# Trip count of the shared node-phase pipeline loop and how many of its last trips are unrolled

A Trainium2 kernel in raw Bass, reviewed for correctness before it was run.

## The reference

~~~python
import numpy as np
import jax
import jax.numpy as jnp
def _softmax(x, axis=-1):
    return jax.nn.softmax(x, axis=axis)
def _gelu(x):
    return jax.nn.gelu(x, approximate=True)
def _silu(x):
    return jax.nn.silu(x)
def _sigmoid(x):
    return jax.nn.sigmoid(x)
def _layernorm(x, axis=-1, eps=1e-05):
    m = jnp.mean(x, axis=axis, keepdims=True)
    v = jnp.var(x, axis=axis, keepdims=True)
    return (x - m) / jnp.sqrt(v + eps)
def _scatter_add(tgt, idx, src, axis=0):
    return tgt.at[idx].add(src)
def _segment_sum(src, seg, n):
    return jax.ops.segment_sum(src, seg, n)
kernel_name = 'mk_gnn_preln_d1_gnn_r64_b369c9'
def setup_inputs(seed: int=0):
    np.random.seed(seed)
    _w = jnp.asarray
    def _rec_inputs():
        import jax
        import jax.numpy as jnp
        _gk = jax.random.key(seed)
        x = -2.321e-05 + 0.0625 * jax.random.normal(jax.random.fold_in(_gk, 1), (50000, 256), jnp.float32)
        src = jax.random.randint(jax.random.fold_in(_gk, 2), (12500,), 0, 50000, jnp.int32)
        dst = jnp.minimum((50000 * jax.random.uniform(jax.random.fold_in(_gk, 3), (12500,)) ** 2.0).astype(jnp.int32), 49999)
        _o = jnp.argsort(dst, stable=True)
        src = src[_o]
        dst = dst[_o]
        edge_type_240 = jax.random.randint(jax.random.fold_in(_gk, 12), (12500,), 0, 240, jnp.int32)
        edge_weight = jax.random.uniform(jax.random.fold_in(_gk, 13), (12500,), jnp.float32, 0.0, 0.999994)
        return (x, src, dst, edge_type_240, edge_weight)
    x, src, dst, edge_type_240, edge_weight = _rec_inputs()
    def _L0_gnn_setup():
        import jax, jax.numpy as jnp
        import numpy as np
        N = 50000
        R = 240
        D = 256
        B = 10
        E = 5000
        RATE = 0.1
        LN_EPS = 1e-05
        def _time_decay(etimes, current_time):
            td = jnp.maximum(current_time - etimes, 0.0)
            td = td / (td.max() + 1e-08)
            return jnp.exp(-RATE * td)[:, None]
        def _rgcn_layer(h, basis, comp, loop_w, bias, src, dst, etypes, enorm):
            hsrc = h[src]
            coef = comp[etypes]
            msg = jnp.zeros_like(hsrc)
            for b in range(basis.shape[0]):
                msg = msg + coef[:, b:b + 1] * (hsrc @ basis[b])
            msg = msg * enorm
            agg = jax.ops.segment_sum(msg, dst, num_segments=h.shape[0])
            return agg + bias + h @ loop_w
        key = jax.random.key(seed)
        ks = jax.random.split(key, 16)
        s = 1.0 / np.sqrt(D)
        return {'entity_emb': jax.random.normal(ks[0], (N, D), jnp.float32) * s, 'basis1': jax.random.normal(ks[1], (B, D, D), jnp.float32) * s, 'comp1': jax.random.normal(ks[2], (R, B), jnp.float32) * 0.3, 'loop_w1': jax.random.normal(ks[3], (D, D), jnp.float32) * s, 'bias1': jnp.zeros((D,), jnp.float32), 'basis2': jax.random.normal(ks[4], (B, D, D), jnp.float32) * s, 'comp2': jax.random.normal(ks[5], (R, B), jnp.float32) * 0.3, 'loop_w2': jax.random.normal(ks[6], (D, D), jnp.float32) * s, 'bias2': jnp.zeros((D,), jnp.float32), 'ln_g': jnp.ones((D,), jnp.float32), 'ln_b': jnp.zeros((D,), jnp.float32), 'etimes': jax.random.uniform(ks[7], (E,), jnp.float32), 'current_time': jnp.float32(1.0), 'src': jax.random.randint(ks[8], (E,), 0, N), 'dst': jax.random.randint(ks[9], (E,), 0, N), 'etypes': jax.random.randint(ks[10], (E,), 0, R)}
    _L0_gnn_all = _L0_gnn_setup()
    _L0_gnn_in = {k: v for k, v in _L0_gnn_all.items() if k in ('basis1', 'comp1', 'loop_w1', 'bias1', 'basis2', 'comp2', 'loop_w2', 'bias2', 'ln_g', 'ln_b', 'current_time')}
    del _L0_gnn_all
    return {'x': x, 'src': src, 'dst': dst, 'edge_type_240': edge_type_240, 'edge_weight': edge_weight, 'L0_gnn_basis1': _L0_gnn_in['basis1'], 'L0_gnn_comp1': _L0_gnn_in['comp1'], 'L0_gnn_loop_w1': _L0_gnn_in['loop_w1'], 'L0_gnn_bias1': _L0_gnn_in['bias1'], 'L0_gnn_basis2': _L0_gnn_in['basis2'], 'L0_gnn_comp2': _L0_gnn_in['comp2'], 'L0_gnn_loop_w2': _L0_gnn_in['loop_w2'], 'L0_gnn_bias2': _L0_gnn_in['bias2'], 'L0_gnn_ln_g': _L0_gnn_in['ln_g'], 'L0_gnn_ln_b': _L0_gnn_in['ln_b'], 'L0_gnn_current_time': _L0_gnn_in['current_time']}
def reference(x, src, dst, edge_type_240, edge_weight, L0_gnn_basis1, L0_gnn_comp1, L0_gnn_loop_w1, L0_gnn_bias1, L0_gnn_basis2, L0_gnn_comp2, L0_gnn_loop_w2, L0_gnn_bias2, L0_gnn_ln_g, L0_gnn_ln_b, L0_gnn_current_time):
    import jax
    import jax.numpy as jnp
    def _L0_gnn_ref(entity_emb, basis1, comp1, loop_w1, bias1, basis2, comp2, loop_w2, bias2, ln_g, ln_b, etimes, current_time, src, dst, etypes):
        import jax, jax.numpy as jnp
        import numpy as np
        N = 50000
        R = 240
        D = 256
        B = 10
        E = 5000
        RATE = 0.1
        LN_EPS = 1e-05
        def _time_decay(etimes, current_time):
            td = jnp.maximum(current_time - etimes, 0.0)
            td = td / (td.max() + 1e-08)
            return jnp.exp(-RATE * td)[:, None]
        def _rgcn_layer(h, basis, comp, loop_w, bias, src, dst, etypes, enorm):
            hsrc = h[src]
            coef = comp[etypes]
            msg = jnp.zeros_like(hsrc)
            for b in range(basis.shape[0]):
                msg = msg + coef[:, b:b + 1] * (hsrc @ basis[b])
            msg = msg * enorm
            agg = jax.ops.segment_sum(msg, dst, num_segments=h.shape[0])
            return agg + bias + h @ loop_w
        enorm = _time_decay(etimes, current_time)
        h_init = entity_emb
        h = h_init
        h = jax.nn.relu(_rgcn_layer(h, basis1, comp1, loop_w1, bias1, src, dst, etypes, enorm))
        h = jax.nn.relu(_rgcn_layer(h, basis2, comp2, loop_w2, bias2, src, dst, etypes, enorm))
        h = h + h_init
        mu = h.mean(-1, keepdims=True)
        var = ((h - mu) ** 2).mean(-1, keepdims=True)
        return (h - mu) * jax.lax.rsqrt(var + LN_EPS) * ln_g + ln_b
    h = jnp.maximum(_layernorm(x, axis=-1), 0.0)
    x = x + _L0_gnn_ref(h, L0_gnn_basis1, L0_gnn_comp1, L0_gnn_loop_w1, L0_gnn_bias1, L0_gnn_basis2, L0_gnn_comp2, L0_gnn_loop_w2, L0_gnn_bias2, L0_gnn_ln_g, L0_gnn_ln_b, edge_weight, L0_gnn_current_time, src, dst, edge_type_240)
    return x
_drawn_inputs = setup_inputs
def setup_inputs(seed=0):
    import zlib
    import numpy as np
    out = dict(_drawn_inputs(seed))
    spreads = {'L0_gnn_bias1': (0.0, 0.1),
     'L0_gnn_bias2': (0.0, 0.1),
     'L0_gnn_ln_g': (1.0, 0.2),
     'L0_gnn_ln_b': (0.0, 0.1)}
    factors = {}
    for name, (base, spread) in spreads.items():
        noise = np.random.default_rng([zlib.crc32(name.encode()), seed]).standard_normal(out[name].shape)
        drawn = base * np.exp(spread * noise) if base else spread * noise
        out[name] = jnp.asarray(drawn.astype(out[name].dtype))
    for name, factor in factors.items():
        out[name] = (out[name] * factor).astype(out[name].dtype)
    return out
~~~

## The kernel before

This version deadlocked:

~~~text
DeadlockException: Deadlock detected!
simulate(): machine quiescent with 5 timeline(s) still parked — deadlock:
  core 0 I-8384: parked on SemWait { wait: SyncWait { sync_type: semaphore, id: 211, ant_name: Some("c_out1"), wait_mode: sem_ge_imm, wait_value: Some(784), wait_reg: None }, receive_overhead_ns: 0 }
  core 0 I-8390: parked on SemWait { wait: SyncWait { sync_type: semaphore, id: 97, ant_name: Some("barrier_Pool_Activation_PE_DVE_SP_release"), wait_mode: sem_ge_imm, wait_value: Some(1), wait_reg: None }, receive_overhead_ns: 4 }
  core 0 I-8392: parked on SemWait { wait: SyncWait { sync_type: semaphore, id: 97, ant_name: Some("barrier_Pool_Activation_PE_DVE_SP_release"), wait_mode: sem_ge_imm, wait_value: Some(1), wait_reg: None }, receive_overhead_ns: 12 }
  core 0 I-8394: parked on SemWait { wait: SyncWait { sync_type: semaphore, id: 97, ant_name: Some("barrier_Pool_Activation_PE_DVE_SP_release"), wait_mode: sem_ge_imm, wait_value: Some(1), wait_reg: None }, receive_overhead_ns: 11 }
  core 0 I-8398: parked on SemWait { wait: SyncWait { sync_type: semaphore, id: 96, ant_name: Some("barrier_Pool_Activation_PE_DVE_SP_gather"), wait_mode: sem_ge_imm, wait_value: Some(4), wait_reg: None }, receive_overhead_ns: 8 }
  The program has branches, so an instruction said to be still to come may never run.
[cut]
~~~

Parts that the change does not touch are left out, as marked.

~~~python
from contextlib import ExitStack
import concourse.bass as bass
from concourse import mybir
ALU = mybir.AluOpType
ACT = mybir.ActivationFunctionType
AX = mybir.AxisListType
F32 = mybir.dt.float32
F32R = mybir.dt.float32r
I32 = mybir.dt.int32
RMAX = bass.bass_isa.ReduceOp.max
P = 128
LN_EPS = 1e-5
RATE = 0.1
def rgcn_kernel(nc, x, src, dst, edge_type, edge_time, basis1, comp1, loop_w1, bias1,
                basis2, comp2, loop_w2, bias2, ln_g, ln_b, current_time, out):
    N, D = x.shape
    E = src.shape[0]
    R, B = comp1.shape
    KH = D // P
    ET = -(-E // P)
    FULL = E // ET
    REST = E - FULL * ET
    TG = 4
    GR = TG * P
    NG = -(-N // GR)
    NQ = NG * TG // 2
    W2 = 2 * D
    NBK = B * D // W2
    CH = 2 * (NBK - 1)
    TA = 8
    TE = 4
    XS = 4
    assert KH == 2 and W2 == 512 and B == 2 * NBK and NG % 2 == 0 and ET % 2 == 0
    assert FULL == P - 1 and E - FULL * ET > 0
    pre1 = nc.dram_tensor("pre1", (N + P, D), F32, kind="Internal").ap()
    agg2 = nc.dram_tensor("agg2", (N + P, D), F32, kind="Internal").ap()
    def base(g):
        return N - GR if isinstance(g, int) and g == NG - 1 else g * GR
    def rows(t, g):
        return t[bass.ds(base(g), GR), :].rearrange("(p j) d -> p (j d)", p=P)
    with ExitStack() as ctx:
        def sb(name, shape, dt=F32):
            return ctx.enter_context(nc.sbuf_tensor(name, shape, dt))
        def sem(name):
            return ctx.enter_context(nc.semaphore(name))
        ident = sb("ident", [P, P])
        tril = sb("tril", [P, P])
        ones_rows = sb("ones_rows", [P, P], F32R)
        bias_rows = sb("bias_rows", [P, W2], F32R)
        bias_raw = sb("bias_raw", [2, D])
        bias_hi = sb("bias_hi", [2, D])
        bias_hr = sb("bias_hr", [2, D], F32R)
        bias_lo = sb("bias_lo", [2, D])
        agg_init = sb("agg_init", [P, TG, D])
        zero_row = sb("zero_row", [P, D])
        g_bc = sb("g_bc", [P, 2, D])
        b_bc = sb("b_bc", [P, 2, D])
        eps = sb("eps", [P, 1])
        basis_raw = sb("basis_raw", [P, KH, B * D])
        basis_hi = sb("basis_hi", [P, KH, B * D], F32R)
        basis_lo = sb("basis_lo", [P, KH, B * D], F32R)
        loop_raw = sb("loop_raw", [P, 2, KH, D])
        loop_hi = sb("loop_hi", [P, 2, KH, D], F32R)
        loop_lo = sb("loop_lo", [P, 2, KH, D], F32R)
        src_i = sb("src_i", [P, ET], I32)
        type_i = sb("type_i", [P, ET], I32)
        dst_i = sb("dst_i", [P, ET], I32)
        src_type = sb("src_type", [P, ET, 2], I32)
        dst_f = sb("dst_f", [P, ET])
        spare = sb("spare", [P, ET])
        dst_row = sb("dst_row", [P, P, ET], I32)
        etime = sb("etime", [P, ET])
        ctime = sb("ctime", [P, 1])
        decay = sb("decay", [P, ET])
        tmax = sb("tmax", [P, 4])
        rstd = sb("rstd", [P, NG * TG])
        nmr = sb("nmr", [P, NG * TG])
        xg = sb("xg", [P, XS, TG * D])
        zg = sb("zg", [P, 2, TG * D])
        og = sb("og", [P, 2, TG * D])
        ag = sb("ag", [P, 2, TG * D])
        hi = sb("hi", [P, 2, W2], F32R)
        lo = sb("lo", [P, 2, W2], F32R)
        st = sb("st", [P, 4, 6])
        mv = sb("mv", [P, 2, TG, 2])
        std = sb("std", [P, 2, TG])
        xe = sb("xe", [P, TE, D])
        ids = sb("ids", [P, TE, 2], I32)
        cr = sb("cr", [P, TE, B])
        cw = sb("cw", [P, 2, B])
        acc = sb("acc", [P, 2, 2, D])
        msg = sb("msg", [P, 2, D])
        same = sb("same", [P, 2, P])
        junk = sb("junk", [P, P])
        dup = sb("dup", [P, 2])
        magg = sb("magg", [P, 2, D])
        sidx = sb("sidx", [P, 2, 1], I32)
        est = sb("est", [P, 6])
        emv = sb("emv", [P, 2])
        estd = sb("estd", [P, 1])
        enr = sb("enr", [P, 2])
        spot = dst_row[:, :, :].rearrange("q p t -> q (p t)").bitcast(F32)
        def carve(at, n):
            return spot[:, at * W2:(at + n) * W2].rearrange("p (s w) -> p s w", w=W2)
        h0, v, y, yg, xb = carve(0, 2), carve(2, 2), carve(4, 2), carve(6, 2), carve(8, 4)
        cst = sb("cst", [P, 2, 6])
        cmv = sb("cmv", [P, 2, 2, 2])
        cstd = sb("cstd", [P, 2, 2])
        cnr = sb("cnr", [P, 2, 2, 2])
        psT = [ctx.enter_context(nc.psum_tensor(f"psT{i}", [P, W2], F32)) for i in range(2)]
        psM = [ctx.enter_context(nc.psum_tensor(f"psM{i}", [P, W2], F32)) for i in range(NBK)]
        psS = ctx.enter_context(nc.psum_tensor("psS", [P, W2], F32))
        s_w = sem("s_w")
        s_pool_go = sem("s_pool_go")
        s_dve_go = sem("s_dve_go")
        s_small = sem("s_small")
        s_edges = sem("s_edges")
        s_clear = sem("s_clear")
        s_const = sem("s_const")
        s_pool = sem("s_pool")
        s_loop_hi = sem("s_loop_hi")
        s_loop_lo = sem("s_loop_lo")
        s_bias = sem("s_bias")
        s_bias_hi = sem("s_bias_hi")
        s_basis_raw = sem("s_basis_raw")
        s_basis_hi = [sem(f"s_basis_hi{l}") for l in range(2)]
        s_basis_lo = [sem(f"s_basis_lo{l}") for l in range(2)]
        s_td = sem("s_td")
        s_tmax = sem("s_tmax")
        s_exp = sem("s_exp")
        s_dst = sem("s_dst")
        s_dummy = sem("s_dummy")
        s_agg_init = sem("s_agg_init")
        s_agg = sem("s_agg")
        a_x = [sem(f"a_x{i}") for i in range(XS)]
        a_st = sem("a_st")
        a_mv = sem("a_mv")
        a_std = sem("a_std")
        a_rstd = sem("a_rstd")
        a_nmr = sem("a_nmr")
        a_zd = sem("a_zd")
        a_za = sem("a_za")
        a_tr = sem("a_tr")
        a_hi = sem("a_hi")
        a_lo = sem("a_lo")
        a_mm = sem("a_mm")
        a_ev = sem("a_ev")
        a_out = [sem(f"a_out{i}") for i in range(2)]
        names = ["ids", "stat", "mv", "std", "rstd", "nmr", "z", "tr", "hi", "lo", "mm", "cw", "init", "comb",
                 "msg", "same", "dup", "dupc", "sidx", "smm", "magg", "scat"]
        e = [{n: sem(f"e{l}_{n}") for n in names} for l in range(2)]
        for l in range(2):
            e[l]["row"] = [sem(f"e{l}_row{i}") for i in range(TE)]
            e[l]["coef"] = [sem(f"e{l}_coef{i}") for i in range(TE)]
        c_p = [sem(f"c_p{i}") for i in range(2)]
        c_x = [sem(f"c_x{i}") for i in range(XS)]
        c_a = [sem(f"c_a{i}") for i in range(2)]
        c_out = [sem(f"c_out{i}") for i in range(2)]
        c_tr = sem("c_tr")
        c_hi = sem("c_hi")
        c_lo = sem("c_lo")
        c_mm = sem("c_mm")
        c_h0 = sem("c_h0")
        c_v = sem("c_v")
        c_st = sem("c_st")
        c_mv = sem("c_mv")
        c_std = sem("c_std")
        c_rstd = sem("c_rstd")
        c_nmr = sem("c_nmr")
        c_y = sem("c_y")
        c_yg = sem("c_yg")
        c_xb = sem("c_xb")
        c_o = sem("c_o")
        def after(eng, s, count):
            if not isinstance(count, int) or count > 0:
                eng.wait_ge(s, count)
        def ran(i, n):
            return not isinstance(i, int) or 0 <= i < n
        def looped(eng, first, trips, late, body):
            for it in range(first, 1):
                body(it)
            with eng.Fori(1, trips - late) as it:
                body(it)
            for it in range(trips - late, trips):
                body(it)
        def node_loop(eng, body):
            looped(eng, -1, NQ // TA + 1, 2, body)
        def edge_loop(eng, body):
            looped(eng, -1, ET // TE + 1, 2, body)
        block = ctx.enter_context(nc.Block())
        def flat(v):
            return v.rearrange("(a n) -> a n", a=1)
        @block.sync
        def _(sp):
            sp.dma_start(loop_raw[:, 0], loop_w1.rearrange("(k p) n -> p k n", p=P)).then_inc(s_w, 16)
            sp.dma_start(loop_raw[:, 1], loop_w2.rearrange("(k p) n -> p k n", p=P)).then_inc(s_w, 16)
            for r in range(2):
                sp.dma_start(bias_raw[r:r + 1, :], flat(bias1)).then_inc(s_small, 16)
            sp.dma_start(ctime[:, :], flat(current_time).to_broadcast([P, 1])).then_inc(s_small, 16)
            for j in range(2):
                sp.dma_start(g_bc[:, j, :], flat(ln_g).to_broadcast([P, D])).then_inc(s_small, 16)
                sp.dma_start(b_bc[:, j, :], flat(ln_b).to_broadcast([P, D])).then_inc(s_small, 16)
            def load_x(it):
                for k in range(XS):
                    g = XS * it + k
                    if not ran(g, NG):
                        continue
                    after(sp, a_zd, 2 * g - 2 * XS + 2)
                    after(sp, a_za, 2 * g - 2 * XS + 2)
                    sp.dma_start(xg[:, k], rows(x, g)).then_inc(a_x[k], 16)
            def load_edges():
                for j in range(TG):
                    sp.dma_start(agg_init[:, j, :], flat(bias2).to_broadcast([P, D])).then_inc(s_agg_init, 16)
                sp.wait_ge(s_clear, 5)
                for t, v in ((src_i, src), (type_i, edge_type), (dst_i, dst), (etime, edge_time)):
                    sp.dma_start(t[0:FULL, :], v[0:FULL * ET].rearrange("(p t) -> p t", t=ET)).then_inc(s_edges, 16)
                    sp.dma_start(t[FULL:P, 0:REST], flat(v[FULL * ET:E])).then_inc(s_edges, 16)
                sp.dma_start(dst_row[:, :, :].rearrange("q p t -> q (p t)")[:, 0:E],
                             flat(dst).to_broadcast([P, E])).then_inc(s_edges, 16)
                for kh in range(KH):
                    sp.dma_start(basis_raw[:, kh], basis1[:, kh * P:(kh + 1) * P, :].rearrange("b p n -> p b n")
                                 ).then_inc(s_basis_raw, 16)
            load_x(0)
            load_edges()
            with sp.Fori(1, NG // XS) as it:
                load_x(it)
            load_x(NG // XS)
            sp.wait_ge(s_agg_init, 16 * TG)
            with sp.Fori(0, NG - 1) as g:
                sp.dma_start(rows(agg2, g), agg_init[:, :, :].rearrange("p j d -> p (j d)")).then_inc(s_agg, 16)
            sp.wait_ge(s_agg, 16 * (NG - 1))
            sp.dma_start(rows(agg2, NG - 1), agg_init[:, :, :].rearrange("p j d -> p (j d)")).then_inc(s_agg, 16)
            sp.wait_ge(s_basis_hi[0], KH)
            sp.wait_ge(s_basis_lo[0], KH)
            sp.dma_start(basis_raw[:, 0], basis2[:, 0:P, :].rearrange("b p n -> p b n")).then_inc(s_basis_raw, 16)
            sp.dma_start(basis_raw[:, 1], basis2[:, P:D, :].rearrange("b p n -> p b n")).then_inc(s_basis_raw, 16)
            def load_c(it):
                for k in range(XS):
                    g = XS * it + k
                    if not ran(g, NG):
                        continue
                    s = k % 2
                    after(sp, c_tr, 2 * g - 2)
                    sp.dma_start(zg[:, s], rows(pre1, g)).then_inc(c_p[s], 16)
                    after(sp, c_xb, 2 * g - 2 * XS + 2)
                    after(sp, c_h0, 2 * g - 2 * XS + 2)
                    sp.dma_start(xg[:, k], rows(x, g)).then_inc(c_x[k], 16)
                    if isinstance(g, int) and g == 0:
                        sp.wait_ge(e[1]["scat"], 16 * ET)
                    after(sp, c_mm, 2 * g - 2)
                    sp.dma_start(ag[:, s], rows(agg2, g)).then_inc(c_a[s], 16)
            sp.wait_ge(e[0]["scat"], 16 * ET)
            load_c(0)
            with sp.Fori(1, NG // XS) as it:
                load_c(it)
            load_c(NG // XS)
            sp.wait_ge(c_out[0], 16 * (NG // 2))
            sp.wait_ge(c_out[1], 16 * (NG // 2))
        @block.gpsimd
        def _(pool):
            pool.memset(ident[:], 0.0).then_inc(s_pool, 1)
            pool.memset(tril[:], 1.0).then_inc(s_pool, 1)
            pool.memset(ones_rows[:].bitcast(F32), 0.0).then_inc(s_pool, 1)
            pool.wait_ge(s_pool, 3)
            pool.affine_select(out=ident[:], in_=ident[:], compare_op=ALU.not_equal, fill=1.0, base=0,
                               pattern=[[-1, P]], channel_multiplier=1).then_inc(s_const, 1)
            pool.affine_select(out=tril[:], in_=tril[:], compare_op=ALU.is_gt, fill=0.0, base=0,
                               pattern=[[-1, P]], channel_multiplier=1).then_inc(s_const, 1)
            pool.memset(ones_rows[0:2, :].bitcast(F32), 1.0).then_inc(s_const, 1)
            pool.memset(eps[:], LN_EPS).then_inc(s_const, 1)
            pool.memset(bias_rows[:].bitcast(F32), 0.0).then_inc(s_const, 1)
            pool.memset(src_i[:], 0).then_inc(s_clear, 1)
            pool.memset(type_i[:], 0).then_inc(s_clear, 1)
            pool.memset(dst_i[:], N + P - 1).then_inc(s_clear, 1)
            pool.memset(etime[:], 3.0e38).then_inc(s_clear, 1)
            pool.memset(dst_row[:, FULL, :], N + P - 1).then_inc(s_clear, 1)
            pool.memset(zero_row[:], 0.0).then_inc(s_dst, 1)
            pool.iota(spare[:], pattern=[[0, ET]], base=N, channel_multiplier=1,
                      allow_small_or_imprecise_dtypes=True).then_inc(s_dst, 1)
            pool.wait_ge(s_dst, 1)
            for t in (pre1, agg2):
                pool.dma_start(t[N:N + P, :], zero_row[:]).then_inc(s_dummy, 16)
            pool.wait_ge(s_edges, 16 * 9)
            pool.tensor_copy(src_type[:, :, 0], src_i[:]).then_inc(s_pool, 1)
            pool.tensor_copy(src_type[:, :, 1], type_i[:]).then_inc(s_pool, 1)
            pool.wait_ge(s_pool, 5)
            pool.wait_ge(s_td, 3)
            pool.partition_all_reduce(tmax[:, 1:2], tmax[:, 0:1], P, RMAX).then_inc(s_tmax, 1)
            for l in range(2):
                el = e[l]
                table = x if l == 0 else pre1
                comp = comp1 if l == 0 else comp2
                target = pre1 if l == 0 else agg2
                if l == 0:
                    pool.wait_ge(s_dummy, 32)
                else:
                    pool.wait_ge(e[0]["scat"], 16 * ET)
                    pool.wait_ge(e[0]["cw"], ET)
                    pool.wait_ge(e[0]["tr"], ET)
                def gather(t, s, turn):
                    after(pool, el["row"][s], 16 * turn)
                    after(pool, el["coef"][s], 16 * turn)
                    pool.tensor_copy(ids[:, s], src_type[:, bass.ds(t, 1), :].rearrange("p a b -> p (a b)")).then_inc(el["ids"], 1)
                    pool.wait_ge(el["ids"], t + 1)
                    after(pool, el["tr"], t - TE + 1)
                    pool.sem_inc(s_pool_go, 1)
                    pool.indirect_dma_start(out=xe[:, s], out_offset=None, in_=table[:, :],
                                            in_offset=bass.IndirectOffsetOnAxis(ap=ids[:, s, 0:1], axis=0)
                                            ).then_inc(el["row"][s], 16)
                    after(pool, el["cw"], t - TE + 1)
                    pool.sem_inc(s_pool_go, 1)
                    pool.indirect_dma_start(out=cr[:, s], out_offset=None, in_=comp[:, :],
                                            in_offset=bass.IndirectOffsetOnAxis(ap=ids[:, s, 1:2], axis=0)
                                            ).then_inc(el["coef"][s], 16)
                def scatter(t, s):
                    after(pool, el["scat"], 16 * t)
                    if l == 0 and isinstance(t, int) and t == 0:
                        pool.wait_ge(a_out[0], 16 * (NG // 2))
                        pool.wait_ge(a_out[1], 16 * (NG // 2))
                    if l == 1 and isinstance(t, int) and t == 0:
                        pool.wait_ge(s_agg, 16 * NG)
                    pool.wait_ge(el["magg"], t + 1)
                    pool.wait_ge(el["sidx"], t + 1)
                    pool.sem_inc(s_pool_go, 1)
                    pool.indirect_dma_start(out=target[:, :],
                                            out_offset=bass.IndirectOffsetOnAxis(ap=sidx[:, s, :], axis=0),
                                            in_=magg[:, s], in_offset=None, compute_op=ALU.add
                                            ).then_inc(el["scat"], 16)
                def edges(it):
                    for k in range(TE):
                        t = TE * it + k
                        if ran(t + 3, ET):
                            gather(t + 3, (k + 3) % TE, it + (k + 3) // TE)
                        if ran(t - 1, ET):
                            scatter(t - 1, (k - 1) % 2)
                edge_loop(pool, edges)
            def nodes_c(it):
                for k in range(TA):
                    q = TA * it + k - 2
                    if ran(q, NQ):
                        h = (k - 2) % 2
                        if h == 0:
                            pool.wait_ge(c_x[(k - 2) // 2 % XS], 16 * (it + 1 + (k - 2) // TA))
                        after(pool, c_o, q - 3)
                        pool.tensor_tensor(xb[:, (k - 2) % 4], xg[:, (k - 2) // 2 % XS, h * W2:(h + 1) * W2],
                                           b_bc[:, :, :].rearrange("p j d -> p (j d)"), ALU.add).then_inc(c_xb, 1)
                        pool.wait_ge(c_y, q + 1)
                        after(pool, c_o, q - 1)
                        pool.tensor_tensor(yg[:, h], y[:, h],
                                           g_bc[:, :, :].rearrange("p j d -> p (j d)"), ALU.mult).then_inc(c_yg, 1)
            node_loop(pool, nodes_c)
        @block.tensor
        def _(pe):
            pe.wait_ge(s_const, 5)
            pe.wait_ge(s_bias, 2)
            pe.wait_ge(s_loop_hi, 1)
            pe.wait_ge(s_loop_lo, 1)
            def transposes(bank, tile, done):
                n = tile.shape[1] // P
                for i in range(n):
                    last = pe.transpose(psT[bank][:, i * P:(i + 1) * P], tile[:, i * P:(i + 1) * P], ident[:])
                last.then_inc(done, 1)
            def node_products(layer, b, done):
                for j in range(2):
                    o = psM[b][:, j * D:(j + 1) * D]
                    for kh in range(KH):
                        c = (j * KH + kh) * P
                        for h, w in ((hi, loop_hi), (hi, loop_lo), (lo, loop_hi)):
                            last = pe.matmul(o, h[:, b, c:c + P], w[:, layer, kh, :], start=False,
                                             stop=(j == 1 and kh == KH - 1 and h is lo), skip_group_check=True)
                last.then_inc(done, 1)
            def nodes_a(it):
                for k in range(TA):
                    q = TA * it + k
                    if ran(q + 1, NQ):
                        pe.wait_ge(a_zd, q + 2)
                        pe.wait_ge(a_za, q + 2)
                        after(pe, a_hi, q)
                        after(pe, a_lo, q)
                        h = (k + 1) % 2
                        transposes(h, zg[:, (k + 1) // 2 % 2, h * W2:(h + 1) * W2], a_tr)
                    if ran(q, NQ):
                        after(pe, a_ev, q - 1)
                        pe.wait_ge(a_hi, q + 1)
                        pe.wait_ge(a_lo, q + 1)
                        pe.matmul(psM[k % 2][:], ones_rows[:], bias_rows[:], start=True, stop=False, skip_group_check=True)
                        node_products(0, k % 2, a_mm)
            def nodes_c(it):
                for k in range(TA):
                    q = TA * it + k
                    if ran(q + 1, NQ):
                        h, s = (k + 1) % 2, (k + 1) // 2 % 2
                        if h == 0:
# ... lines 394 to 396 left out
                        transposes(h, zg[:, s, h * W2:(h + 1) * W2], c_tr)
                    if ran(q, NQ):
                        h, s = k % 2, k // 2 % 2
                        if h == 0:
# ... lines 401 to 408 left out
            for l in range(2):
# ... lines 410 to 421 left out
                if l == 0:
                    pe.wait_ge(a_ev, NQ)
                else:
                    pe.wait_ge(e[0]["magg"], ET)
# ... lines 426 to 454 left out
        def _(act):
# ... lines 456 to 462 left out
            def nodes_a(it):
                for k in range(TA):
                    q = TA * it + k
                    if ran(q - 1, NQ):
                        h, s = (k - 1) % 2, (k - 1) // 2 % 2
                        if h == 0:
                            after(act, a_out[s], 16 * (2 * it + (k - 1) // 4))
                        act.wait_ge(a_mm, q)
                        act.activation(og[:, s, h * W2:(h + 1) * W2], psM[h][:], ACT.Copy).then_inc(a_ev, 1)
                    if ran(q + 1, NQ):
                        act.wait_ge(a_tr, q + 2)
                        after(act, a_mm, q)
                        split_hi((k + 1) % 2, W2, a_hi)
                    if ran(q + 3, NQ):
                        act.wait_ge(a_nmr, 4 * it + (k + 3) // 2 + 1)
                        after(act, a_tr, q)
# ... lines 479 to 505 left out
            split_basis(0)
            with act.Fori(1, NQ // TA - 1) as it:
                nodes_a(it)
            nodes_a(NQ // TA - 1)
            nodes_a(NQ // TA)
            for l in range(2):
                el = e[l]
# ... lines 513 to 546 left out
            def nodes_c(it):
                for k in range(TA):
                    q = TA * it + k
                    def h0_c(j):
                        a = k % 2 * W2 + j * D
                        c = bass.ds(2 * q + j, 1)
                        return act.activation(h0[:, k % 2, j * D:(j + 1) * D], xg[:, k // 2, a:a + D], ACT.Relu,
                                              bias=nmr[:, c], scale=rstd[:, c])
                    if ran(q, NQ):
                        if k % 2 == 0:
                            act.wait_ge(c_x[k // 2], 16 * (it + 1))
                        after(act, c_v, q - 1)
                        h0_c(0)
                    if ran(q + 1, NQ):
                        act.wait_ge(c_tr, q + 2)
                        after(act, c_mm, q)
                        split_hi((k + 1) % 2, W2, c_hi)
                    if ran(q, NQ):
                        h0_c(1).then_inc(c_h0, 1)
                    if ran(q - 2, NQ):
                        s = (k - 2) % 2
                        act.wait_ge(c_nmr, q - 1)
# ... lines 569 to 572 left out
                        last.then_inc(c_y, 1)
                    if ran(q - 1, NQ):
                        act.wait_ge(c_mv, q)
                        after(act, c_rstd, q - 2)
# ... lines 577 to 585 left out
        def _(dve):
# ... lines 587 to 600 left out
            def nodes_a(it):
                for k in range(TA):
                    q = TA * it + k
                    if ran(q + 3, NQ):
                        h, s = (k + 3) % 2, (k + 3) // 2
                        dve.wait_ge(a_nmr, 4 * it + s + 1)
# ... lines 607 to 609 left out
                        dve.tensor_scalar(zg[:, s % 2, o:o + D], xg[:, s % XS, o:o + D], rstd[:, c], nmr[:, c],
                                          ALU.mult, ALU.add).then_inc(a_zd, 1)
                    if ran(q + 1, NQ):
                        dve.wait_ge(a_hi, q + 2)
                        split_lo((k + 1) % 2, W2, a_lo)
# ... lines 615 to 664 left out
            split_basis(0)
            with dve.Fori(1, NQ // TA - 1) as it:
                nodes_a(it)
            nodes_a(NQ // TA - 1)
            nodes_a(NQ // TA)
            dve.wait_ge(s_td, 8)
            dve.wait_ge(s_exp, 1)
# ... lines 672 to 741 left out
            def nodes_c(it):
                for k in range(TA):
                    q = TA * it + k
                    if ran(q - 2, NQ):
                        b = (k - 2) % 2
                        dve.wait_ge(c_std, q - 1)
# ... lines 748 to 750 left out
                        dve.scalar_tensor_tensor(out=cnr[:, b, 1], in0=cmv[:, b, :, 0], scalar=-1.0, in1=cnr[:, b, 0],
                                                 op0=ALU.mult, op1=ALU.mult).then_inc(c_nmr, 1)
                    if ran(q - 1, NQ):
                        b = (k - 1) % 2
                        dve.wait_ge(c_h0, q)
                        after(dve, c_y, q - 2)
                        dve.wait_ge(c_mm, q)
                        dve.scalar_tensor_tensor(out=v[:, b], in0=psM[b][:], scalar=0.0, in1=h0[:, b],
                                                 op0=ALU.max, op1=ALU.add).then_inc(c_v, 1)
                    if ran(q - 4, NQ):
                        h, s = (k - 4) % 2, (k - 4) // 2 % 2
                        if h == 0:
# ... lines 763 to 765 left out
                        dve.tensor_tensor(og[:, s, h * W2:(h + 1) * W2], yg[:, h], xb[:, (k - 4) % 4], ALU.add).then_inc(c_o, 1)
                    if ran(q + 1, NQ):
                        dve.wait_ge(c_hi, q + 2)
                        split_lo((k + 1) % 2, W2, c_lo)
                    if ran(q - 1, NQ):
                        b = (k - 1) % 2
                        dve.wait_ge(c_v, q)
# ... lines 773 to 783 left out
_INS = ['x', 'src', 'dst', 'edge_type_240', 'edge_weight', 'L0_gnn_basis1', 'L0_gnn_comp1', 'L0_gnn_loop_w1',
        'L0_gnn_bias1', 'L0_gnn_basis2', 'L0_gnn_comp2', 'L0_gnn_loop_w2', 'L0_gnn_bias2', 'L0_gnn_ln_g',
        'L0_gnn_ln_b', 'L0_gnn_current_time']
def kernel(**inputs):
# ... lines 788 to 793 left out
    for name in _INS:
# ... lines 795 to 798 left out
        args.append(nc.dram_tensor(f"in_{name}_dram", a.shape, _mybir.dt.from_np(a.dtype), kind="ExternalInput").ap())
    shape = inputs['x'].shape
    out = nc.dram_tensor("out_0_dram", shape, _mybir.dt.from_np(_np.dtype('float32')), kind="ExternalOutput").ap()
# ... lines 802 to 805 left out
~~~

## The change

The node phases are software pipelines: in trip `it`, step `k`, each engine works on half-groups at fixed offsets from `q = TA * it + k`, and `ran` drops steps outside the range. The previous build stopped with the sync engine waiting for the last output store on `c_out[1]`. The change gives `node_loop` one more trip so that the deepest pipeline stage can drain. It also unrolls one more trip at the end, so the hardware loop keeps its range and the added trip is filtered by `ran` while the kernel is built.

~~~diff
--- before.py
+++ after.py
@@ -183,9 +183,9 @@
                 body(it)
             for it in range(trips - late, trips):
                 body(it)
         def node_loop(eng, body):
-            looped(eng, -1, NQ // TA + 1, 2, body)
+            looped(eng, -1, NQ // TA + 2, 3, body)
         def edge_loop(eng, body):
             looped(eng, -1, ET // TE + 1, 2, body)
         block = ctx.enter_context(nc.Block())
         def flat(v):
~~~

## The check

The check is the build for the chip, then a run in the instruction-level simulator with its race detector on. The run must end, and the outputs must be finite and agree with the reference within bounds. The ways it can end:

A. it passes
B. a data race: two accesses to the same memory (SBUF, PSUM or DRAM) that nothing orders, a PSUM bank conflict among them
C. a semaphore race: a wait that different increments can meet, or an increment or clear that is not ordered with a wait and can change what the wait sees
D. deadlock or hang: instructions wait on each other for ever, whether the build finds the cycle, the simulator stops, or the run times out
E. NaN or inf turns up in an output or on the way
F. wrong values: finite, but they differ from the reference by more than the check allows
G. a read of memory that was never written or still holds another tile's data, or an access out of bounds
H. the build refuses the kernel: no space, an operand or instruction that the hardware rules do not allow, or a check of the builder such as low-precision accumulation
I. the chip stops the program with an error

## The review, before the run

**Sizes.** N = 50000 and GR = 512 give NG = 98 and NQ = 196. With TA = 8, `NQ // TA` is 24.

**Old drain.** There were 25 trips, so the last `q` was 8·24 + 7 = 199. The DVE stage `ran(q - 4, NQ)` reaches 195 there, so `c_o` gets all 196 increments. A stage at offset 5 reaches only 194 and misses half-group 195, the second half of group 97. The deadlock report fits: SP had passed `c_out[0]` at 784 and was parked on `c_out[1]` at 784 = 16·49. The other parked instructions are on the closing barrier. One store was missing, and its group has parity 1. The store itself is in lines left out of the ACT block. Since `c_out[0]` was complete, its offset must be 5 or 6; an offset of 7 would also have lost group 96.

**New drain.** There are 26 trips with `late` = 3. `eng.Fori(1, trips - late)` is Fori(1, 23), exactly as before (25 − 2), and trips 23, 24 and 25 are unrolled. Trip 25 covers q = 200..207. Offset 5 gives 195 at k = 0 and offset 6 gives 195 at k = 1, so either is covered.

**What else trip 25 emits.** Every visible step is guarded by `ran` on a Python int.
- Pool uses `q = TA * it + k - 2`, at least 198: nothing.
- PE uses `q` and `q + 1`: nothing.
- DVE uses `q - 4` at the deepest, at least 196: nothing.
- ACT `q - 2` and shallower: nothing.
- If PE's `nodes_a` also goes through `node_loop`, it emits nothing either.
- ACT and DVE drive `nodes_a` with their own explicit loops, which are unchanged.

**Waits of the added store.** It needs `c_o` at 196 at most. DVE reached the closing barrier in the old run, so that value is reached. No new wait can form a cycle. SP then sees 49·16 on both `c_out` semaphores.

**`og` reuse and `c_out`.** Group 97 uses slot 1, last stored by group 95. DVE wrote group 97 into `og` in the old run too and finished, so its reuse wait was met. After group 97 nothing writes `og` again. Provided that hidden reuse wait covers the previous store of the slot, each `c_out[s]` has one store in flight, so an early partial count cannot be mistaken for completion.

**Overlapping tail, the place deserving least trust.** `base(97)` is 49488, while group 96 covers 49152..49663. Rows 49488..49663 of `out` are therefore written by both stores, which use different semaphores. By the Trainium skill's DMA page, two DMAs on one queue are not ordered, so the last store needs a wait on `c_out[0]`. That line is hidden. The same overlap in `agg2` is handled explicitly by `sp.wait_ge(s_agg, 16 * (NG - 1))`. The same pattern for `pre1` went through phase A without a report. The hidden lines have room for such a wait, and it would be satisfiable.

**Aliased scratch.** `h0`, `v`, `y`, `yg` and `xb` lie over `dst_row`: 24 KiB needed out of 50176 bytes. ACT's first write follows `c_tr`, and PE transposes only after its layer-2 edge work. Pool writes `xb` after its last scatter waited on `sidx` and `magg`. Neither order changes.

**Uninitialised data.** Rows 49664..49999 of `out` were unwritten before and are now stored. The pad rows of `pre1` and `agg2` are zeroed under `s_dummy`.

**Numerics.** They are untouched. The hi/lo float32r products stay compensated and the variance has `eps`. The padded edges carry time 3.0e38, which should clamp to zero. The old run never reached the comparison with the reference, so a small risk of wrong values remains.

Chances: A 0.81, B 0.07, C 0.02, D 0.03, E 0.01, F 0.04, G 0.01, H 0.005, I 0.005.

Forecast: A.

## The result

The version passed the check.

## Why

**What the earlier run decides.** The two versions differ in one line. In the earlier run SP had issued all its loads and passed `sp.wait_ge(c_out[0], 16 * (NG // 2))`. It was parked on the next wait, `c_out[1]` at 784 = 16·49, the last instruction of its body. The other four parked instructions are on the closing barrier, which comes after each engine's own body. So no engine was stuck at a data wait inside a node phase. One store of odd parity had never been emitted.

**The count that was short.** NG = 98, NQ = 196 and `NQ // TA` = 24. With 25 trips the last `q` is 8·24 + 7 = 199. DVE's `ran(q - 4, NQ)` just reaches 195 there, so group 97 was fully computed into `og`. A step at a larger offset had no trip left for half-group 195. Trip 25 gives `q` = 200..207, enough for any offset from 5 to 12 to reach half-group 195. The run now ends, which confirms the count.

**Why the extra trip adds nothing else.** Trip 25 is a Python int, so `ran` drops steps at build time. Pool's smallest index is 198, PE's 200, that of DVE's visible steps 196 and that of ACT's visible steps 198. All are outside 0..195.

**Why `late` rose too.** `eng.Fori(1, trips - late)` stays `Fori(1, 23)`, as in the earlier run. The last trips must be Python ints because `ran` accepts every register value. With 26 trips and `late` = 1 (not run), trip 24 would run inside `Fori`. At k = 6 Pool would have `q` = 196 and a wait for `c_x[2]` at 16·25 = 400. Groups 2, 6, ..., 94 give only 24·16 = 384, so Pool could not finish, even if no earlier wait stopped it or another engine first.

`base(g)` has the same need. It returns `N - GR` = 49488 for group 97 only when `g` is an int. A register `g` would give 49664, and 49664 + 512 = 50176 runs past row 50000. By the visible lines, `late` = 2 would still have kept trips 24 and 25 unrolled (not run).

**Overlapping rows.** Groups 96 and 97 both cover rows 49488..49663. For `agg2` the order is visible: `sp.wait_ge(s_agg, 16 * (NG - 1))` waits for the full total of 97 transfers before the last one is issued. Layer 2's scatter then waits for `16 * NG`. For `pre1`, layer 1's scatter waits for both `a_out` semaphores at 784, which orders the scatter after both stores; what orders the two stores with each other is in lines left out. For `out`, the store and any wait before it are in lines left out. The pass with the race detector on shows that no unordered overlap was reported, not which line orders it.

**End of the kernel.** SP's final waits ask for the full count of each parity: groups 0, 2, ..., 96 and 1, 3, ..., 97 are 49 stores each. A partial count cannot satisfy them. Rows 49664..49999, 336 in all, come only from group 97.

**What stays open.** The store's exact offset, the `og` reuse waits and the wait between the last two stores are not visible. The earlier run says nothing about values. Only the passing run shows that the output built from the edge stages, the hi/lo products and both layer norms agrees with the reference within the check's bounds.

## On a chip

No chip run is shown. By the Trainium skill's page "DMA: Bandwidth & Descriptors", two DMAs on one queue are not ordered by the queue, so on a chip the order in which the last two `out` stores write their shared rows rests on a semaphore wait, which, if present, lies in lines left out. The same page says a scatter index repeated within one accumulating DMA loses additions, so the chip result also depends on the `same`, `dup` and `sidx` stages giving unique rows, and their code is left out as well.

## The review in hindsight

The forecast was right. The deciding step was to compute the last `q` of the old loop, 199, and to set it against DVE's offset 4 and the parked list. That showed a store that was never emitted, rather than a cycle of waits. The review then checked that the visible steps emit nothing unwanted in trip 25 and that the hardware loop keeps its range.

One inference was tighter than the code allows. "Since `c_out[0]` was complete, its offset must be 5 or 6; an offset of 7 would also have lost group 96" assumes that the store sits at the step of the group's second half. If it sits at the first half's step, group 97 needs 194 plus the offset and group 96 needs 192 plus the offset, and the old limit of 199 then fits 6 or 7. The conclusion stands, since trip 25 reaches 207.

The remark that `pre1` "went through phase A without a report" is about other stores than those of `out`. It is weak support for the order of the `out` stores. The review kept the `out` overlap as its least trusted place, which was fair.

## What to carry to other kernels

In a software pipeline with stage offsets, take the largest offset of any stage on any engine and check that the last trip's highest index minus that offset still reaches the last item. When trips are added, check that every trip with an out-of-range step, or with a special last address, is still unrolled where the guard can see a Python int. When a deadlock shows one engine in a final wait and all the others at the closing barrier, look for an increment that was never emitted before looking for a cycle.
